# A change to a kernel

A Trainium2 kernel in raw Bass. Each change is traced through the code before it is run; then its result is given, and at the end why.

## The kernel

This version passes the check below. Parts that the changes do not touch are left out, as marked.

~~~python
from contextlib import ExitStack
import concourse.bass as bass
from concourse import mybir
F32 = mybir.dt.float32
BF16 = mybir.dt.bfloat16
I32 = mybir.dt.int32
U32 = mybir.dt.uint32
U8 = mybir.dt.uint8
ALU = mybir.AluOpType
ACT = mybir.ActivationFunctionType
AX = mybir.AxisListType.X
D = 256
H = 16
HD = 16
NB = 2
S = 512
SK = 1024
FK = 256
NT = NB * S // 128
# ... lines 20 to 39 left out
class Steps:
    def __init__(self, sem, n=0):
        self.sem, self.n = sem, n
    def up(self):
        self.n += 1
        return self.sem, 1
    def now(self):
        return self.sem, self.n
def build(nc, A, out):
# ... lines 49 to 51 left out
    def sem(name):
        if name not in made:
            made[name] = ctx.enter_context(nc.semaphore(name))
        return made[name]
    def sb(name, shape, dt):
        return ctx.enter_context(nc.sbuf_tensor(name, shape, dt))
    X = sb("X", [128, NT, D], F32)
    XT = sb("XT", [128, 2, NT * 128], F32)
    CT = sb("CT", [128, 2 * SK], F32)
# ... lines 61 to 84 left out
    W = sb("W", [128, 8 * SLOT], F32)
# ... lines 86 to 99 left out
    KMg = W[:, a0 + 3072:a0 + 4096]
    SMg = W[:, a0 + 4096:a0 + 5120]
    PTg = W[:, a0 + 5120:a0 + 6144]
    NRg = W[:, a0 + 7168:a0 + 8192].rearrange("p (t c) -> p t c", c=D)
# ... lines 104 to 115 stand in the diff
    BS = W[:, 16384:17408].bitcast(BF16)
    b1r = W[0:32, 15360:15488]
    ident = sb("ident", [128, 128], F32)
    upper = sb("upper", [128, 128], BF16)
    onesb = sb("onesb", [128, 128], BF16)
# ... lines 121 to 126 stand in the diff
    NW = sb("NW", [128, 5, 32], F32)
    rlf = sb("rlf", [128, 4, 4], F32)
    hm = sb("hm", [128, 8], F32)
    nmx = sb("nmx", [128, 1], F32)
# ... lines 131 to 136 left out
    LG = sb("LG", [128, NT, 8], F32)
# ... lines 138 to 165 left out
    PS = ctx.enter_context(nc.psum_tensor("PS", [128, 8, 512], F32))
# ... lines 167 to 172 left out
    o_v = out[0:NB * S, :].rearrange("(t p) c -> p t c", p=128)
    ctx_v = A["ctxT"].rearrange("(k p) (b n) -> p k b n", p=128, b=NB)
    def bb(ap, n):
        return ap.unsqueeze(len(ap.shape)).to_broadcast(list(ap.shape) + [n])
    def row_bc(ap):
        return ap.rearrange("(a n) -> a n", a=1).to_broadcast([128, ap.shape[0]])
# ... lines 179 to 200 left out
    def bank_uses():
        six, seven = [], []
        after = (["close1", "project1", "rows0_1", "x1_0", "q1_0"], ["rows1_1"])
        for l in range(NB):
# ... lines 205 to 220 left out
        return {6: ordered(six), 7: ordered(seven)}
    USES = bank_uses()
    HEADS_W = (2, 3, 0, 1, 6, 7, 4, 5)
    ROWS_TURN, LOGITS = (7, 1), (7, 2)
# ... lines 225 to 232 stand in the diff
        BESIDE_E[(1, *place)] = BESIDE_E.get((1, *place), []) + jobs
    LATE_COUNTS = {(2, 2): 0, (2, 3): 0, (3, 0): 0, (3, 1): 3, (3, 2): 4, (3, 3): 4, (4, 0): 3, (4, 1): 2}
    LATE_TOPS = {}
    waiting = [(s, i) for s in (4, 5) for i in range(8)]
    for place, count in LATE_COUNTS.items():
        LATE_TOPS[place], waiting = waiting[:count], waiting[count:]
    TURN_3 = 3
    PIECES = {0: (1, 1, 1, 2), 1: (3, 1, 1, 0), 2: (4, 2, 3, 3)}
    def tops_of(l, n, gap):
        if l and (n, gap) in LATE_TOPS:
            return LATE_TOPS[n, gap]
        s, first = (n + 1, 4 + 2 * gap) if gap < 2 else (n + 2, 2 * gap - 4)
        return [(s, i) for i in (first, first + 1) if s < STEPS]
# ... lines 246 to 249 left out
    def ring_uses():
        m, e = [], []
        for l in range(NB):
            m += [("top", l, 0, i) for i in range(8)] + [("top", l, 1, i) for i in range(4)]
            for n in range(STEPS):
                for gap in range(4):
                    m += [("top", l, s, i) for s, i in tops_of(l, n, gap)]
                    m += BESIDE_M.get((l, n, gap), [])
# ... lines 258 to 261 left out
    def m_bank(use):
        return (M_USES[use] - 1) % 3
    def exponential_banks():
        banks, before, last, turn = {}, {}, {}, 0
        for use, n in E_USES.items():
            if use[0] == "weights" and use[2] == STEPS - 1 and use[3] % 4 > 1:
                bank = (m_bank(f"rows{use[1]}_0_1") + use[3] % 4 - 1) % 3
# ... lines 269 to 275 left out
    def m_claim(use):
        if M_USES[use] > 3:
            pe.wait_ge(sem("m_free"), M_USES[use] - 3)
        return m_bank(use)
    def e_claim(use):
        if E_BEFORE[use]:
            pe.wait_ge(sem("e_free"), E_BEFORE[use])
        return e_bank(use)
    def m_full(use):
        return sem("m_full"), M_USES[use]
    def e_full(use):
        return sem("e_full"), E_USES[use]
    def m_freed(use):
        return sem("m_free"), M_USES[use]
    def e_freed(use):
        return sem("e_free"), E_USES[use]
# ... lines 292 to 327 left out
    own = Steps(sem("dve_own"))
    pool_own = Steps(sem("pool_early"))
    def settle(v, ins):
        ins.then_inc(*v.up())
        dve.wait_ge(*v.now())
    def inverse_root_steps(v, c0, n):
# ... lines 334 to 338 left out
        for _ in range(3):
            yield
# ... lines 341 to 343 left out
    def aggregates(v, c0, srcs, come=None):
        n = len(srcs)
        for i in range(n):
# ... lines 347 to 349 left out
            yield
        dve.wait_ge(*v.now())
        for i in range(n):
            dve.bn_aggr(MV[:, c0 + i, :], ST[:, c0 + i, :]).then_inc(*v.up())
        dve.wait_ge(*v.now())
    def moments(v, c0, srcs, come=None):
        n = len(srcs)
        yield from aggregates(v, c0, srcs, come)
        yield
        yield from inverse_root_steps(v, c0, n)
        return dve.scalar_tensor_tensor(NW[:, 4, c0:c0 + n], MV[:, c0:c0 + n, 0], -1.0, NW[:, 2, c0:c0 + n], ALU.mult, ALU.mult)
    def statistics(v, name, srcs, fast=True, come=None):
        last = yield from moments(v, COLUMN[name], srcs, come)
        last.then_inc(sem(NORM_SEM[fast]), 1)
        dve.wait_ge(sem(NORM_SEM[fast]), NORMS[fast][name])
    def settle_pool(p, ins):
        ins.then_inc(*p.up())
        pool.wait_ge(*p.now())
# ... lines 368 to 403 left out
    def load_up(r):
        if r >= UPS:
            sp.wait_ge(sem("up_x"), r - UPS + 1)
        e = sp.value_load(tei[0:1, r:r + 1], min_val=0, max_val=E1 - 1)
        o = up_weights(r)
# ... lines 409 to 445 stand in the diff
    def compact(kind, f):
        return sem("compact"), ((3, 4), (7, 10), (11, 12))[kind][f]
    def spread(q, dst, kind, r, f=None):
        if f is None:
            return q.dma_start(dst[0:128:2, r::2, :], CP[64 * r:64 * r + 64, kind, :, :])
        return q.dma_start(dst[0:128:2, 2 * f + r, :], CP[64 * r:64 * r + 64, kind, f, :])
    def sp_start():
# ... lines 453 to 458 left out
        sp.dma_start(m1i, A["mask1"].rearrange("b (q p) n -> p (b q) n", p=128)).then_inc(sem("m1"), 16)
# ... lines 460 to 462 left out
        sp.wait_ge(sem("counted"), 1)
        sp.dma_start(KT[ROW_MASK:128:32, :, :].rearrange("p g (b n) -> p (g b) n", n=FK),
                     mval0[0:4, :].unsqueeze(1).to_broadcast([4, NG * NB, FK])).then_inc(sem("masked"), 16)
# ... lines 466 to 481 left out
    def pool_start():
        c = sem("consts")
        pool.memset(ident[:, :], 0.0).then_inc(c, 1)
        pool.memset(onesb[:, :], 1.0).then_inc(c, 1)
        pool.memset(upper[:, :], 1.0).then_inc(c, 1)
        pool.wait_ge(c, 3)
        pool.affine_select(out=ident[:, :], in_=ident[:, :], compare_op=ALU.not_equal, fill=1.0, base=0,
# ... lines 489 to 516 left out
        pool.iota(RB[1][:, 0, R_TOKEN:R_TOKEN + 1].bitcast(I32), pattern=[[0, 1]], base=NB * S, channel_multiplier=1
                  ).then_inc(sem("pads"), 1)
    def act_start():
# ... lines 520 to 535 left out
        act.activation(XT[:, 0, 0:512], PS[:, 2, :], ACT.Copy).then_inc(sem("xt"), 1)
# ... lines 537 to 546 left out
        act.wait_ge(sem("stats"), NORMS[True]["x0_1"])
        for i in (2, 3):
            normal_act("x0_1", i, XN[:, 4 + i, :], X[:, 4 + i, :]).then_inc(sem("xn"), 1)
        act.wait_ge(*at(0, "turned", 3))
        act.activation(XT[:, 0, 512:1024], PS[:, 3, :], ACT.Copy).then_inc(sem("xt"), 1)
# ... lines 552 to 558 stand in the diff
    def keys_compact(f):
        act.wait_ge(*at(0, "k_ps", f + 1))
        act.activation(CP[:, 0, f, :], PS[:, f, :], ACT.Identity, bias=cols[:, C_COMPACT, 2 + f:3 + f]).then_inc(sem("compact"), 1)
    def queries_compact(n, bank):
        act.wait_ge(*at(0, "q_ps", n + 1))
# ... lines 564 to 572 stand in the diff
        q.dma_start(m0i[:, 2 * i:2 * i + 2, :], A["mask0"].rearrange("(q p) n -> p q n", p=128)[:, 2 * i:2 * i + 2, :]
                    ).then_inc(sem(f"m0_{i}"), 16)
    def keys_out(g, bank):
        act.wait_ge(*at(1, "k_ps", g + 1))
        act.activation(KT[:, g, :], PS[:, bank, :], ACT.Identity, bias=cb[:, 3, g:g + 1], scale=cols[:, C_GK, g:g + 1]
# ... lines 578 to 584 left out
    def pe_start():
        def keys_half(f, b):
            for k in range(2):
                m = pe.matmul(half(f, b), WP[:, 0, k, f * 128:(f + 1) * 128], CTf[:, k, b * FK:(b + 1) * FK],
# ... lines 589 to 595 left out
        for _ in range(WARM):
            pe.matmul(PS[:, 5, 0:128], onesb[:, :], onesb[:, :], start=True, stop=True)
        pe.wait_ge(sem("wp_0"), 16)
        for b in range(NB):
# ... lines 600 to 610 left out
        values_of(1)
        pe.wait_ge(*compact(0, 1))
        pe.wait_ge(sem("wp_2"), 16)
        pe.wait_ge(*at(0, "xt", 2))
# ... lines 615 to 626 stand in the diff
        if f == 0:
            pe.wait_ge(*at(0, "xt", 4))
            pe.wait_ge(*at(0, "qt", 48))
        else:
            pe.wait_ge(sem("vals"), 2)
        projected_T(3 + f, 2, f, XT[:, :, 512:1024]).then_inc(sem("q_ps"), 1)
    def dve_start():
        v = own
# ... lines 635 to 643 left out
        dve.wait_ge(*v.now())
# ... lines 645 to 653 left out
        dve.wait_ge(*v.now())
        dve.tensor_tensor(cb[:, 2, :], cb[:, 2, :], cols[:, C_MASK, :], ALU.add).then_inc(*v.up())
        dve.tensor_scalar(cb[:, 0, :], cols[:, C_COMPACT, :], 0.25, None, ALU.mult).then_inc(sem("col_bias"), 1)
        mask0_ones(1)
        values(0)
# ... lines 659 to 672 stand in the diff
        dve.wait_ge(sem("vals_ps"), j // 2 + 1)
        dve.tensor_tensor(by_value(VV[:, j, :]), by_head(half(4 + j // 2, j)), by_head(BC[:, 0, :]), ALU.add
                          ).then_inc(sem("vals"), 1)
    def by_value(row):
        return row[:, 0:H * VW].rearrange("p (h v) -> p h v", v=VW)[:, :, 0:HD]
    def dve_wg():
        dve.wait_ge(*m_full("wg"))
        ps = PS[:, m_bank("wg"), :]
        dve.tensor_copy(b1c[:, :], ps[:, 24:56]).then_inc(sem("b1"), 1)
        dve.tensor_copy(wgs[:, :, :].rearrange("p a e -> p (a e)"), ps[:, 0:24]).then_inc(sem("m_free"), 1)
    def deviations_pool(p, name, n):
# ... lines 684 to 689 left out
        for _ in range(3):
# ... lines 691 to 696 left out
    def early_pool():
        p = pool_own
        pool.wait_ge(*m_freed("wg"))
# ... lines 700 to 702 left out
        for _ in range(4):
# ... lines 704 to 713 left out
    def pe_scores(l, s, i):
        if s == STEPS:
            return
        b, g, use = s // 4, s % 4, ("top", l, s, i)
# ... lines 718 to 723 left out
        bank = m_claim(use)
        for q in range(2):
            c = 512 * b + 128 * (2 * (i // 4) + q)
            m = pe.matmul(PS[:, bank, q * FK:(q + 1) * FK], QT[r:r + 32, g, c:c + 128],
                          KT[r:r + 32, g, b * FK:(b + 1) * FK], start=True, stop=True)
        m.then_inc(sem("m_full"), 1)
    def pe_weights(l, s, k):
        b, g, i, use = s // 4, s % 4, HEADS_W[k], ("weights", l, s, k)
# ... lines 732 to 734 left out
        bank = e_claim(use)
        pe.matmul(PS[:, bank, :], KT[r:r + 32, g, b * FK + kb * 128:b * FK + (kb + 1) * 128],
                  QT[r:r + 32, g, 512 * b:512 * (b + 1)], start=True, stop=True).then_inc(sem("e_full"), 1)
    def pe_turn_max(l, s):
        if s == STEPS:
            return
        pe.wait_ge(*m_freed(("top", l, s, 7)))
# ... lines 742 to 745 left out
    def pe_outputs(l, s, kb):
# ... lines 747 to 752 left out
        for j in range(4):
            h = 4 * g + j
            m = pe.matmul(PS[32 * j:32 * j + 32, 6, :], VV[:, 2 * b + kb, h * VW:h * VW + 32], PX[s % 2][:, 4 * kb + j, :],
                          start=(kb == 0), stop=(kb == 1), skip_group_check=True)
# ... lines 757 to 792 left out
    def turn_ring(use, rows):
        turn4(e_claim(use + "_0"), rows, 0).then_inc(sem("e_full"), 1)
        turn4(m_claim(use + "_1"), rows, 1).then_inc(sem("m_full"), 1)
# ... lines 796 to 799 left out
    def pe_beside(l, n, gap):
        if l == 0:
            if (n, gap) == (0, 1):
                pe.wait_ge(sem("wg_sq"), 1)
                bank = m_claim("wg")
                for k in range(2):
# ... lines 806 to 815 stand in the diff
            elif (n, gap) == (5, 3):
                pe.wait_ge(sem("wp_3"), 16)
                pe.wait_ge(*e_freed("close0_0"))
                pe.wait_ge(*m_freed("close0_1"))
                for j in range(2):
                    project_half(m_claim(f"project0_{j}"), j, 3, 0).then_inc(sem("m_full"), 1)
# ... lines 822 to 824 left out
            if (n, gap) == LOGITS:
                pe.wait_ge(*e_freed("rows0_0_0"))
                pe.wait_ge(*m_freed("rows0_0_1"))
                pe.wait_ge(sem("wgc"), 2)
                logits_pe(0, 0, 4, 0).then_inc(sem("logits_ps"), 1)
        else:
# ... lines 831 to 833 left out
            if (n, gap) == Q1_MADE:
                pe.wait_ge(*e_freed("x1_1_0"))
                pe.wait_ge(*m_freed("x1_1_1"))
                for j in range(2):
                    project_half(e_claim(f"q1_1_{j}"), j, 2, 1).then_inc(sem("e_full"), 1)
# ... lines 839 to 841 left out
                    turned_heads(e_claim(f"q1t1_{g}"), RB[1], g).then_inc(sem("e_full"), 1)
# ... lines 843 to 845 left out
    def pe_first():
# ... lines 847 to 849 left out
        for i in range(8):
            pe_scores(0, 0, i)
            if i == 1:
                turn_second()
            elif i in (5, 7):
# ... lines 855 to 860 stand in the diff
        pe.wait_ge(*compact(2, 1))
        pe.wait_ge(sem("vals"), 4)
    def pe_pairs(l, n, gap):
        tops = tops_of(l, n, gap)
# ... lines 865 to 898 left out
    def dve_top(l, s, i):
        use = ("top", l, s, i)
        dve.wait_ge(*m_full(use))
        q, c = 2 * (i // 4), 32 * (i % 4) + ROW_MAX
        dve.tensor_reduce(NM[:, s % 2, q:q + 2, c], PS[:, m_bank(use), :].rearrange("p (q n) -> p q n", q=2), AX, ALU.max
                          ).then_inc(sem("m_free"), 1)
# ... lines 905 to 925 left out
    def combine(v, b):
        for t in range(4 * b, 4 * b + 4):
# ... lines 928 to 930 left out
            yield
        dve.wait_ge(*v.now())
    def combined_statistics(v):
# ... lines 934 to 937 left out
        yield from deviations(v, "x1_0")
    def queries_begun(v):
        yield from gates0(v, 1)
        for t in range(4, 8):
# ... lines 942 to 944 left out
            yield
        yield from deviations(v, "x1_1")
    def queries_norm(v):
        dve.wait_ge(*e_freed("q1_1_1"))
        for j in range(4):
            dve.bn_stats(ST[:, COLUMN["q1_1"] + j, :], RW[:, j, :]).then_inc(*v.up())
            yield
        yield from deviations(v, "q1_1")
    def deviations(v, name):
        c0 = COLUMN[name]
        dve.wait_ge(*v.now())
        for i in range(c0, c0 + 4):
            dve.bn_aggr(MV[:, i, :], ST[:, i, :]).then_inc(*v.up())
        dve.wait_ge(*v.now())
        yield from inverse_root_steps(v, c0, 4)
# ... lines 960 to 968 left out
        dve_add_max(l, 0)
        dve_top(l, 1, 2)
        dve_top(l, 1, 3)
    def dve_beside(l, n, gap):
# ... lines 973 to 980 stand in the diff
                for j in range(2):
                    use, xj = f"project0_{j}", X[:, 2 * j:2 * j + 2, :]
                    dve.wait_ge(*m_full(use))
                    dve.tensor_tensor(xj, xj, PS[:, m_bank(use), :].rearrange("p (t c) -> p t c", c=D), ALU.add
                                      ).then_inc(sem("m_free"), 1)
# ... lines 986 to 1001 left out
    def dve_step(l, n, v, late, pieces=None):
        for gap in range(4):
            tops = tops_of(l, n, gap)
            for k, (s, i) in enumerate(tops):
# ... lines 1006 to 1008 left out
                if pieces is None:
                    next(late, None)
            if gap == 1 and n > 1 and not tops:
                dve_divide(l, n - 2, v)
            if gap == turn_gap(l, n) and n + 1 < STEPS:
                dve_add_max(l, n + 1)
# ... lines 1015 to 1035 stand in the diff
        use = ("weights", l, s, k)
        act.wait_ge(*e_full(use))
        if (l, s, k) == (0, 1, 6):
            act.wait_ge(*at(0, "qt", 80))
        if s >= 2 and k == 0:
            act.wait_ge(*full(6, ("outputs", l, s - 2)))
        act.activation(PX[s % 2][:, HEADS_W[k], :], PS[:, e_bank(use), :], ACT.Exp).then_inc(sem("e_free"), 1)
    def act_take_out(l, s):
        act.wait_ge(*full(6, ("outputs", l, s)))
        freed(6, act.activation(OS[:, s % 2, :], PS[:, 6, :], ACT.Copy))
    def act_xt(use, banks, b):
        for bank in banks:
            act.wait_ge(*full(bank, use))
            freed(bank, act.activation(XT[:, bank - 6, 512 * b:512 * b + 512], PS[:, bank, :], ACT.Copy))
    def act_xt_ring(use, b):
        act.wait_ge(*e_full(use + "_0"))
        act.activation(XT[:, 0, 512 * b:512 * b + 512], PS[:, e_bank(use + "_0"), :], ACT.Copy).then_inc(sem("e_free"), 1)
    def dve_xt_ring(use, b):
        dve.wait_ge(*m_full(use + "_1"))
        dve.tensor_copy(XT[:, 1, 512 * b:512 * b + 512], PS[:, m_bank(use + "_1"), :]).then_inc(sem("m_free"), 1)
# ... lines 1056 to 1058 left out
    def act_rows(l, b, fast=True):
        name = f"rows{l}_{b}"
# ... lines 1061 to 1068 left out
    def rows_taken_act(l, b):
        act.wait_ge(sem(f"rows_turned_{l}"), 2 * b + 1)
        act.activation(XT[:, 0, b * 512:(b + 1) * 512], PS[:, 0, :], ACT.Copy).then_inc(sem(f"rowsT_{l}"), 1)
    def rows_taken_dve(l, b):
        dve.wait_ge(sem(f"rows_turned_{l}"), 2 * b + 2)
        dve.tensor_copy(XT[:, 1, b * 512:(b + 1) * 512], PS[:, 1, :]).then_inc(sem(f"rowsT_{l}"), 1)
    def dve_rows(l, b):
        name = f"rows{l}_{b}"
        for i in range(4):
            normal_dve(name, i, rows_for(l, b)[i], X[:, 4 * b + i, :]).then_inc(sem("rows"), 1)
# ... lines 1079 to 1088 stand in the diff
        else:
            if (n, gap) == X1_ROWS:
                act.wait_ge(sem("stats"), NORMS[True]["x1_1"])
                for j in (2, 3):
# ... lines 1093 to 1095 left out
            if (n, gap) == Q1_MADE:
                for j in range(2):
                    use = f"q1_1_{j}"
                    act.wait_ge(*e_full(use))
                    act.activation(RW[:, 2 * j:2 * j + 2, :], PS[:, e_bank(use), :].rearrange("p (t c) -> p t c", c=D), ACT.Copy
                                   ).then_inc(sem("e_free"), 1)
# ... lines 1102 to 1110 left out
                    queries_turned(1, g, e_bank(use)).then_inc(sem("e_free"), 1)
# ... lines 1112 to 1114 left out
        for gap in range(4):
# ... lines 1116 to 1123 left out
    def pe_general(l):
# ... lines 1125 to 1140 left out
        for b in range(NB):
# ... lines 1142 to 1163 left out
            for qb in range(4):
                for h in range(H):
# ... lines 1166 to 1168 left out
                    for hf in range(2):
                        m = pe.matmul(PS[:, hf, :], QTg[:, h // 8, qb * 128:(qb + 1) * 128], KMg[:, hf * 512:(hf + 1) * 512],
# ... lines 1171 to 1189 left out
    def dve_general(l, v):
# ... lines 1191 to 1198 left out
        def normal_rows(gamma):
            whole(moments(v, 0, [half(2 + j // 2, j) for j in range(4)])).then_inc(*v.up())
            dve.wait_ge(*v.now())
# ... lines 1202 to 1207 left out
        if l == 0:
            settle(v, dve.tensor_reduce(hm[:, :], ident[:, :].rearrange("p (h d) -> p h d", d=HD), AX, ALU.add))
# ... lines 1210 to 1214 left out
        for b in range(NB):
            for qb in range(4):
                dve.wait_ge(*at(l, "g_mask", 16 * (4 * b + qb + 1)))
                dve.tensor_scalar(MBg[:, qb, :], MIg if l == 0 else MUg, 0.0, (BIG, -1.0e9)[l], ALU.is_equal, ALU.mult
# ... lines 1219 to 1238 left out
            for c in range(2):
                turn()
                if l == 1:
                    normal_rows(True)
                    dve.wait_ge(*v.now())
# ... lines 1244 to 1256 left out
            for qb in range(4):
                for h in range(H):
                    turn()
                    dve.tensor_tensor(SMg, pair(0).rearrange("p a n -> p (a n)"), MBg[:, qb, :], ALU.add).then_inc(*v.up())
                    dve.wait_ge(*v.now())
                    settle(v, dve.tensor_reduce(rl[:, 0:1], SMg, AX, ALU.max))
# ... lines 1263 to 1290 left out
        dve.wait_ge(*v.now())
        dve.wait_ge(*at(l, "g_ct", 32))
    def act_general(l):
        batch, blocks = general_turns(l)
        for b in range(NB):
# ... lines 1296 to 1299 left out
    def sp_general(l):
# ... lines 1301 to 1310 left out
        for b in range(NB):
# ... lines 1312 to 1328 left out
    def logits_dve(l, t0, nt, bank):
        n = (E0, E1)[l]
        ps, lg = PS[:, bank, 0:nt * 8].rearrange("p (t e) -> p t e", e=8)[:, :, 0:n], LG[:, t0:t0 + nt, 0:n]
        if l == 0:
            return dve.tensor_copy(lg, ps)
        return dve.tensor_tensor(lg, ps, rbb[:, :].unsqueeze(1).to_broadcast([128, nt, E1]), ALU.add)
    def first_max(v, u, lg, top):
        l, t0, nt, n, bank = ROUTINGS[u]
        r2, idx = R2[:, t0:t0 + nt, 0:n], rs[:, 2, t0:t0 + nt]
        settle(v, dve.tensor_reduce(top, lg, AX, ALU.max))
        settle(v, dve.tensor_tensor(r2, lg, bb(top, n), ALU.not_equal))
        yield
        settle(v, dve.scalar_tensor_tensor(r2, r2, 100.0, iota_e[:, 8 * (u % 2):8 * (u % 2) + n].unsqueeze(1).to_broadcast([128, nt, n]), ALU.mult, ALU.add))
        settle(v, dve.tensor_reduce(idx, r2, AX, ALU.min))
        yield
        return r2, bb(idx, n)
    def choose_experts(v, u):
        l, t0, nt, n, bank = ROUTINGS[u]
        ts = slice(t0, t0 + nt)
        lg, m1, m2 = LG[:, ts, 0:n], rs[:, 0, ts], rs[:, 1, ts]
        r2, idx = yield from first_max(v, u, lg, m1)
        if l == 0:
            dve.tensor_tensor(OHb[:, 0, ts, :], r2, idx, ALU.is_equal).then_inc(sem("onehot"), 1)
            dve.tensor_tensor(lg, lg, bb(m1, n), ALU.subtract).then_inc(sem("lg"), 1)
            yield
            return
        for b in range(NB):
            dve.tensor_copy(OB1[b][:, :, R_FIRST], rs[:, 2, 4 * b:4 * b + 4]).then_inc(*v.up())
        o1, o2, rest = OHb[:, 0, :, 0:n], OHb[:, 1, :, 0:n], RK[:, :, 0:n]
        settle(v, dve.tensor_tensor(o1, r2, idx, ALU.is_equal))
        settle(v, dve.scalar_tensor_tensor(rest, o1, BIG, lg, ALU.mult, ALU.add))
        yield
        r2, idx = yield from first_max(v, u, rest, m2)
        settle(v, dve.tensor_tensor(o2, r2, idx, ALU.is_equal))
        dve.tensor_tensor(OHb[:, 2, :, 0:n], o1, o2, ALU.add).then_inc(sem("onehot"), 1)
        dve.tensor_tensor(rs[:, 3, :], m2, m1, ALU.subtract).then_inc(sem("lg"), 1)
        yield
    def gates_act(u):
        l, t0, nt, n, bank = ROUTINGS[u]
# ... lines 1368 to 1372 left out
    def gates0(v, u):
        l, t0, nt, n, bank = ROUTINGS[u]
        dve.wait_ge(sem("ex"), u + 1)
        settle(v, dve.tensor_reduce(rs[:, 5, t0:t0 + nt], R1[:, t0:t0 + nt, :], AX, ALU.add))
        settle(v, dve.reciprocal(gw[:, 0, t0:t0 + nt], rs[:, 5, t0:t0 + nt]))
        yield
    def gates1(v):
# ... lines 1380 to 1383 left out
        for b in range(NB):
# ... lines 1385 to 1387 left out
    def ranks_pe(u):
        l, t0, nt, n, bank = ROUTINGS[u]
        pe.wait_ge(sem("onehot"), u + 1)
        oh = OHb[:, 2 * l, t0:t0 + nt, 0:n]
        pe.matmul(PS[:, bank, 64:64 + nt * n], upper[:, :], oh, start=True, stop=False, skip_group_check=True)
        for d in range(1, nt):
            pe.matmul(PS[:, bank, 64 + d * n:64 + nt * n], onesb[:, :], oh[:, 0:nt - d, :], start=False, stop=(d == nt - 1),
                      skip_group_check=True)
        for t in range(nt):
            m = pe.matmul(PS[:, bank, 192:192 + n], onesb[:, :], oh[:, t, :], start=(t == 0), stop=(t == nt - 1))
        return m
    def places0(v, u, raised):
        l, t0, nt, n, bank = ROUTINGS[u]
# ... lines 1401 to 1403 left out
        settle(v, dve.tensor_reduce(rank, r2, AX, ALU.add))
        yield
# ... lines 1406 to 1411 left out
        dve.tensor_reduce(ne[:, u, 0:1], PS[:, bank, 192:192 + n], AX, ALU.max).then_inc(raised[0], 1)
        dve.wait_ge(*raised)
        yield
# ... lines 1415 to 1422 left out
        yield
    def places1(v, raised):
        l, t0, nt, n, bank = ROUTINGS[2]
        tl, base, ends, first = ne[:, 1, 0:n], ne[:, 2, 0:n], ne[:, 3, 0:n], ne[:, 0, 0:n]
        c8 = nt8[:, 0:n, 0:8]
        settle(v, dve.tensor_tensor(c8, bb(PS[:, bank, 192:192 + n], 8), iota_j[:, :].unsqueeze(1).to_broadcast([128, n, 8]), ALU.is_gt))
        settle(v, dve.tensor_reduce(tl, c8, AX, ALU.add))
        yield
        settle(v, dve.tensor_tensor_scan(ends, one8[:, 0:n], tl, 0.0, ALU.mult, ALU.add))
        settle(v, dve.tensor_tensor(base, ends, tl, ALU.subtract))
        settle(v, dve.tensor_scalar(first, base, 128.0, None, ALU.mult))
        yield
        rk = RK[:, :, 0:n]
        dve.tensor_tensor(rk, PS[:, bank, 64:64 + nt * n].rearrange("p (t e) -> p t e", e=n),
                          first.unsqueeze(1).to_broadcast([128, nt, n]), ALU.add).then_inc(raised[0], 1)
        dve.wait_ge(*raised)
        for c in range(2):
            settle(v, dve.tensor_tensor(R2[:, :, 0:n], rk, OHb[:, c, :, 0:n], ALU.mult))
            settle(v, dve.tensor_reduce(posf[:, c, :], R2[:, :, 0:n], AX, ALU.add))
            dve.tensor_copy(posi[:, c, :], posf[:, c, :]).then_inc(sem("pos"), 1)
            yield
    def tables1(v):
# ... lines 1445 to 1448 left out
        settle(v, dve.tensor_reduce(tef[:, :], t3, AX, ALU.add))
        settle(v, dve.tensor_scalar(tef[:, :], tef[:, :], -1.0, None, ALU.add))
        yield
        some, more = ne[:, 1, 0:1], ne[:, 1, 1:2]
        dve.tensor_scalar(some, ends[:, n - 1:n], COUNTS1[0] + 0.5, None, ALU.is_gt).then_inc(*v.up())
        settle(v, dve.tensor_scalar(more, ends[:, n - 1:n], COUNTS1[1] + 0.5, None, ALU.is_gt))
        dve.tensor_tensor(way[:, 0:1], some, more, ALU.add).then_inc(*v.up())
        dve.wait_ge(*v.now())
        dve.tensor_copy(tei[:, :], tef[:, :]).then_inc(sem("tiles"), 1)
        yield
    def scatter(u):
        l, t0, nt, n, bank = ROUTINGS[u]
# ... lines 1461 to 1470 left out
    def scatter_rows(l, c, t):
        off = bass.IndirectOffsetOnAxis(ap=posi[:, c, t:t + 1].bitcast(U32), axis=0)
        return pool.indirect_dma_start(xs1 if l else xs, off, (OB1[t // 4] if l else OB[:, t // 4, :, :])[:, t % 4, :], None)
    def tokens1():
        for b in range(NB):
# ... lines 1476 to 1482 left out
    def ffn0_pe(tiles, beside, mid=lambda i: None, half=lambda i, part: None, begun=lambda: None):
# ... lines 1484 to 1490 left out
        def up(i):
            pe.wait_ge(sem("xs_ready"), i + 1)
            if i < E0:
                pe.wait_ge(*at(0, f"w_{i}", 32))
            if i > 1:
                pe.wait_ge(sem("gelu"), NJ0 * (i - 1))
            for j in range(NJ0):
                if j == NJ0 // 2:
                    half(i, "up")
                for k in range(2):
                    o = expert(i) + k * F0 + j * 128
                    m = pe.matmul(PS[:, up_bank(i), j * 128:(j + 1) * 128], W[:, o:o + 128], XS0[:, i % 2, k, :],
                                  start=(k == 0), stop=(k == 1))
            m.then_inc(sem("up"), 1)
        def down(i):
# ... lines 1506 to 1515 left out
            pe.matmul(PS[:, bk, 0:D], onesb[:, :], BS[:, o:o + D], start=False, stop=True).then_inc(sem("down"), 1)
        first, last = tiles[0], tiles[-1]
        turn_x(first)
        begun()
        for i in tiles:
# ... lines 1521 to 1524 left out
            if i > first:
# ... lines 1526 to 1528 left out
    def ffn0_act(tiles, beside):
        def take_y(i):
# ... lines 1531 to 1533 left out
            act.activation(YO0[:, i % 2, :], PS[:, 3 + i % 2, 0:D], ACT.Copy).then_inc(sem("y_out"), 1)
        first, last = tiles[0], tiles[-1]
        for i in tiles:
            act.wait_ge(sem("up"), i + 1)
# ... lines 1538 to 1543 left out
            if i > first:
# ... lines 1545 to 1551 left out
                dve.wait_ge(sem("up"), i - 1)
# ... lines 1553 to 1564 left out
    def gather0(t, places, ntile):
        off = bass.IndirectOffsetOnAxis(ap=places.bitcast(U32), axis=0)
        return pool.indirect_dma_start(OB[:, t // 4, t % 4, :], None, ys[0:ntile * 128, :], off)
    def ffn0_sp(tiles, come):
# ... lines 1569 to 1577 left out
        first, last = tiles[0], tiles[-1]
        for i in range(first, first + 3):
            load_x(i)
        for i in tiles:
            if i > first:
# ... lines 1583 to 1591 left out
    CHUNKS = NB * NJ1
# ... lines 1593 to 1604 left out
    def shared_down(n):
# ... lines 1606 to 1610 left out
        for t in range(4):
            m = pe.matmul(half(4 + t // 2, t), HS[:, n % 2, t * 128:(t + 1) * 128], W[:, o:o + D],
                          start=(j == 0 and t % 2 == 0), stop=(j == NJ1 - 1), skip_group_check=True)
# ... lines 1614 to 1621 left out
    def shared_act(beside):
        for n in range(CHUNKS):
# ... lines 1624 to 1628 left out
            if r < 128:
                act.activation(UC[0:r, :], PS[64:64 + r, bank, :], ACT.Copy).then_inc(sem("silu"), 1)
# ... lines 1631 to 1651 left out
    SHARED = {"up_g": CHUNKS, "up_u": CHUNKS - NB, "silu": silus(CHUNKS - 1), "mul": CHUNKS, "down1": CHUNKS}
# ... lines 1653 to 1668 left out
        gate, up, rest = UPS_BANKS[r % 2]
        for bank, blocks, mark in ((gate, (0, 128, 256, 384), "up_g"), (up, (640, 768, 896, 1024), "up_u"),
                                   (rest, (512, 1280, 1152), "up_x")):
# ... lines 1672 to 1691 left out
    def act_silu(r):
        gate, up, rest = UPS_BANKS[r % 2]
# ... lines 1694 to 1700 left out
        act.activation(UC1[:, r % 2, :], PS[64:128, rest, 128:256], ACT.Copy).then_inc(sem("silu"), 1)
    def dve_mul(r):
        gate, up, rest = UPS_BANKS[r % 2]
# ... lines 1704 to 1719 left out
    def start_fast_dve():
        v = own
        dve_start()
        def beside(i):
            if i == 1:
                dve.wait_ge(*at(0, "turned", 4))
                dve.tensor_copy(XT[:, 1, 512:1024], PS[:, 6, :]).then_inc(sem("xt"), 1)
            elif i in (3, 5):
# ... lines 1728 to 1734 stand in the diff
        e.wait_ge(sem("over"), 1)
        over = e.value_load(way[0:1, 1:2], min_val=0, max_val=1)
        again = (again_pe, lambda: again_dve(v), again_act, again_pool, again_sp)[i]
        second = (second_pe, lambda: second_dve(Steps(v.sem, v.n)), second_act, lambda: second_pool(TILES0), second_sp)[i]
# ... lines 1739 to 1777 left out
                logits_pe(0, 4, 4, 5).then_inc(sem("logits_ps"), 1)
# ... lines 1779 to 1836 left out
    def again_pe():
# ... lines 1838 to 1849 left out
        for n in range(12):
# ... lines 1851 to 1858 left out
            for q in range(2):
                c = 128 * (2 * (i // 4) + q)
                m = pe.matmul(PS[:, 0, q * FK:(q + 1) * FK], QT[r:r + 32, g, c:c + 128], KT[r:r + 32, g, 0:FK],
# ... lines 1862 to 1864 left out
    def second_pe():
# ... lines 1866 to 1871 left out
        pe.wait_ge(*m_freed("rows1_0_1"))
# ... lines 1873 to 1890 left out
    def fast_dve():
        v = Steps(sem("dve_fast"))
        empty = iter(())
# ... lines 1894 to 1896 left out
        def rows_early():
            dve.wait_ge(*m_freed("project0_1"))
            yield from statistics(v, "rows0_0", rows_of(0))
            yield from dve_rows(0, 0)
        rows = rows_early()
        dve.wait_ge(sem("x_bo"), NT)
        for s in range(4, 8):
            dve_step(0, s, v, rows if s == 6 else empty, ROWS_PIECES if s == 6 else None)
            if s == 5:
                for _ in range(ROWS_BEGUN):
# ... lines 1907 to 1909 left out
        dve.wait_ge(sem("logits_ps"), 1)
# ... lines 1911 to 1922 left out
        def beside(i):
            if i == 0:
                for j in range(2):
                    dve.wait_ge(sem(f"free{6 + j}"), USES[6 + j]["project1"])
                for _ in range(5):
# ... lines 1928 to 1933 left out
                dve.wait_ge(sem("logits_ps"), 2)
# ... lines 1935 to 1952 left out
            elif i == 9:
                settle(v, dve.tensor_scalar(masked1[:, :, :], masked1[:, :, :], 0.0, -1.0e30, ALU.is_equal, ALU.mult))
# ... lines 1955 to 1978 left out
    def again_dve(v):
# ... lines 1980 to 1985 left out
        dve.wait_ge(*v.now())
# ... lines 1987 to 1993 left out
        for n in range(12):
# ... lines 1995 to 2003 left out
            dve.tensor_reduce(NM[:, g, q:q + 2, c], PS[:, 0, :].rearrange("p (q n) -> p q n", q=2), AX, ALU.max
                              ).then_inc(sem("again_xt"), 1)
    def second_dve(v):
        empty = iter(())
        def rows_early():
            yield from statistics(v, "rows1_0", rows_of(0))
            yield from dve_rows(1, 0)
        begun, norm = queries_begun(v), queries_norm(v)
        for s in range(8):
            late = begun if s < X1_ROWS[0] + 1 and s < 2 else rows_early() if s == 6 else norm
            pieces = PIECES.get(s)
            dve_step(1, s, v, late, pieces)
            if pieces:
                continue
            whole(late)
# ... lines 2019 to 2043 left out
    def values_taken(n):
        act.wait_ge(sem("nv_ps"), n + 1)
        act.activation(NV[:, 2 * n:2 * n + 2, :], PS[:, 3 + n, :].rearrange("p (t c) -> p t c", c=D), ACT.Copy
# ... lines 2047 to 2094 left out
    def again_act():
# ... lines 2096 to 2103 left out
        act.activation(XT[:, 0, 0:512], PS[:, 6, :], ACT.Copy).then_inc(sem("again_xt"), 1)
# ... lines 2105 to 2149 left out
    def experts_sp(ntile):
# ... lines 2151 to 2156 left out
        sp.dma_start(out[NB * S:, :], pad).then_inc(sem("begun"), 16)
        sp.dma_start(xs1.rearrange("(t p) c -> p t c", p=128),
                     RB[1][:, 0, 0:ROW1].unsqueeze(1).to_broadcast([128, TILES1, ROW1])).then_inc(sem("wz"), 16)
    def fast_sp():
# ... lines 2161 to 2168 left out
        sp.wait_ge(*m_freed("project0_1"))
# ... lines 2170 to 2184 left out
    def general_pe():
# ... lines 2186 to 2188 left out
        for b in range(NB):
            turn_rows(0, b)
            pe.wait_ge(sem("rowsT_0"), 2 * b + 2)
            logits_pe(0, 4 * b, 4, ROUTINGS[b][4]).then_inc(sem("logits_ps"), 1)
# ... lines 2193 to 2197 left out
        for b in range(NB):
# ... lines 2199 to 2204 left out
        for b in range(NB):
# ... lines 2206 to 2209 left out
            logits_pe(1, 4 * b, 4, 7).then_inc(sem("logits_ps"), 1)
# ... lines 2211 to 2213 left out
    def general_dve():
        v = Steps(sem("dve_general"))
        dve.wait_ge(*m_full(("top", 0, 5, 3)))
# ... lines 2217 to 2225 left out
        def front(l, b):
            whole(statistics(v, f"rows{l}_{b}", rows_of(b), False))
            rows_taken_dve(l, b)
            dve.wait_ge(sem("logits_ps"), 2 * l + b + 1)
# ... lines 2230 to 2237 left out
        for b in range(NB):
# ... lines 2239 to 2243 left out
        for b in range(NB):
# ... lines 2245 to 2249 left out
        for b in range(NB):
# ... lines 2251 to 2257 left out
    def general_act():
        act.wait_ge(sem("g_start"), 1)
        act_general(0)
        for b in range(NB):
# ... lines 2262 to 2265 left out
        for b in range(NB):
            act_x1(b, False)
            act.wait_ge(*at(1, "turned", 2 * b + 1))
            act.activation(XT[:, 0, 512 * b:512 * b + 512], PS[:, 6, :], ACT.Copy).then_inc(sem("xt"), 1)
        act_general(1)
        for b in range(NB):
# ... lines 2272 to 2299 left out
    def routed(e, i, counts):
        e.wait_ge(sem("tiles"), 1)
        if len(counts) == 1:
            tiles1(counts[0])[i]()
            return
        few = e.value_load(way[0:1, 0:1], min_val=0, max_val=2)
        with e.If(few == 0):
            tiles1(counts[0])[i]()
        with e.Else():
            with e.If(few == 1):
                tiles1(counts[1])[i]()
            with e.Else():
                tiles1(counts[2])[i]()
    def tiles1(n):
# ... lines 2314 to 2352 left out
        def dve_way():
# ... lines 2354 to 2359 left out
            def take_slots(r):
                row, mine = XL[:, r % 2, :], slots[:, r, 1:2]
                settle(v, dve.tensor_scalar(mine, row[:, R_FIRST:R_FIRST + 1], tef[:, r:r + 1], None, ALU.is_equal))
# ... lines 2363 to 2376 left out
        def pool_way():
            pool.wait_ge(sem("begun"), 48)
            for r in range(n):
# ... lines 2380 to 2382 left out
                off = bass.IndirectOffsetOnAxis(ap=slots[:, r, 0:1].bitcast(U32), axis=0)
# ... lines 2384 to 2404 left out
    def branch(flag, known, one, none):
        for i, e in enumerate(engines):
            e.wait_ge(*known)
            v = e.value_load(flag, min_val=0, max_val=1)
# ... lines 2409 to 2414 left out
    branch(flags[0:1, 0:1], (sem("flag"), 1), (fast_pe, fast_dve, fast_act, fast_pool, fast_sp),
# ... lines 2416 to 2435 left out
def laid_out(i, np):
    c = np.ascontiguousarray
    a = {
        "x": c(i["x"]).reshape(NB * S, D),
        "ctxT": c(i["ctx_1024"].transpose(2, 0, 1)).reshape(D, NB * SK),
        "mask0": c(i["mask_1x1xSxS2_ik0"]).reshape(S, SK),
# ... lines 2442 to 2461 left out
def kernel(**inputs):
    import numpy as np
    import concourse.bacc as bacc
    from concourse.bass_utils import run_bass_kernel_spmd
    nc = bacc.Bacc("TRN2", target_bir_lowering=False, num_devices=1)
    arrays = laid_out({k: np.asarray(v) for k, v in inputs.items()}, np)
    aps = {n: nc.dram_tensor("in_" + n, v.shape, mybir.dt.from_np(v.dtype), kind="ExternalInput").ap()
           for n, v in arrays.items()}
    out = nc.dram_tensor("out", [NB * S + 128, D], F32, kind="ExternalOutput").ap()
    build(nc, aps, out)
    r = run_bass_kernel_spmd(nc, [{"in_" + n: v for n, v in arrays.items()}], core_ids=[0])
    return r.results[0]["out"][:NB * S].reshape(NB, S, D)
~~~

## The check

Each version is built for the chip and then run in the instruction-level simulator with its race detector on. The run must end, and the outputs must be finite and agree with the reference within bounds. A version can fail by a data race, a semaphore race, a deadlock, NaN or inf, wrong values, a read of memory that it has not written, or a refusal by the build. The simulator fills memory that was never written with NaN and refuses most reads of bytes that still belong to an earlier tile.

## Change 1, to the kernel above

~~~diff
--- before.py
+++ after.py
@@ -104,12 +104,14 @@
     MIg = W[:, a0 + 8192:a0 + 9216].bitcast(I32)
     MUg = W[:, a0 + 8192:a0 + 8448].bitcast(U8)
     m0i = W[:, 0:4096].bitcast(I32).rearrange("p (q n) -> p q n", q=4)
-    mu0 = W[:, 4096:6144].bitcast(BF16).rearrange("p (q n) -> p q n", q=4)
-    mu1 = W[:, 9216:13312].bitcast(BF16).rearrange("p (q n) -> p q n", q=8)
+    m0w = W[:, 0:4096].bitcast(U32).rearrange("p (q n) -> p q n", q=4)
+    mu0 = W[:, 4096:4608].bitcast(BF16).rearrange("p (q n) -> p q n", q=4)
+    mu1 = W[:, 9216:10240].bitcast(BF16).rearrange("p (q n) -> p q n", q=8)
     m1i = W[:, 13312:15360].bitcast(U8).rearrange("p (q n) -> p q n", q=8)
+    m1w = W[:, 13312:15360].bitcast(U32).rearrange("p (q n) -> p q n", q=8)
     masked1 = sb("masked1", [128, 2, FK], F32)
     mc = [W[:, 6144:6400].rearrange("p (q n) -> p q n", q=1), masked1[:, :, :]]
-    mt = [W[:, 6400:6656], W[:, 6656:6912]]
+    mt = [W[:, 6400:6656].rearrange("p (q n) -> p q n", q=1), W[:, 6656:7168].rearrange("p (q n) -> p q n", q=2)]
     bsf = W[0:8, a0 + 14336:a0 + 14592]
     bsp = W[0:8, a0 + 14592:a0 + 14976].bitcast(BF16).rearrange("p (s n) -> p s n", s=3)
     BSZ = W[:, 16384:17408]
@@ -121,6 +123,8 @@
     b1c = sb("b1c", [128, 32], F32)
     flags = sb("flags", [128, 2], I32)
     fsum = sb("fsum", [128, 12], F32)
+    first = sb("first", [128, 12], F32)
+    firstb = sb("firstb", [128, 12], BF16)
     junk = sb("junk", [128, 1], F32)
     MV = sb("MV", [128, 32, 2], F32)
     ST = sb("ST", [128, 32, 6], F32)
@@ -225,8 +229,7 @@
     ROWS_BEGUN, ROWS_PIECES = 0, (2, 2, 1, 4)
     X1_ROWS, X1_TURN, Q1_MADE, Q1_ROWS = (1, 1), (1, 2), (1, 3), (2, 3)
     LATE_HEADS = ((3, 0), (3, 0), (3, 3), (4, 2))
-    BESIDE_M = {(0, 0, 1): ["wg"], (0, 1, 1): ["count0_0"], (0, 1, 3): ["count0_1"], (0, 2, 1): ["count1_0"],
-                (0, 2, 3): ["count1_1"], (0, 5, 1): ["close0_1"], (0, 5, 3): ["project0_0", "project0_1"],
+    BESIDE_M = {(0, 0, 1): ["wg"], (0, 1, 1): ["counts"], (0, 3, 1): ["first_keys"], (0, 5, 1): ["close0_1"], (0, 5, 3): ["project0_0", "project0_1"],
                 (0, *ROWS_TURN): ["rows0_0_1"], (1, *X1_TURN): ["x1_1_1"], (1, 7, 1): ["rows1_0_1"]}
     BESIDE_E = {(0, 5, 1): ["close0_0"], (0, *ROWS_TURN): ["rows0_0_0"], (1, *X1_TURN): ["x1_1_0"], (1, 7, 1): ["rows1_0_0"]}
     for place, jobs in [(Q1_MADE, ["q1_1_0", "q1_1_1"])] + [(LATE_HEADS[g], [f"q1t1_{g}"]) for g in range(NG)]:
@@ -409,37 +412,50 @@
         sp.dma_start(W[:, o:o + 4 * F1].rearrange("p (k n) -> p k n", k=2),
                      A["rguT"][bass.ds(e, 1), :, :].rearrange("a (k p) n -> p (a k) n", p=128)
                      ).then_inc(sem(f"up_w_{r % UPS}"), 16)
-    def key_counts_half(bank, b, mu, hf):
+    def key_counts(bank, c, mu, q0):
         for q in range(4):
-            m = pe.matmul(PS[:, bank, :], onesb[:, :], mu[:, b * 4 + q, hf * 512:(hf + 1) * 512],
-                          start=(q == 0), stop=(q == 3))
+            m = pe.matmul(PS[:, bank, c:c + FK], onesb[:, :], mu[:, q0 + q, :], start=(q == 0), stop=(q == 3))
         return m
-    def key_counts_pe(b, mu):
-        key_counts_half(6, b, mu, 0)
-        return key_counts_half(7, b, mu, 1)
-    def key_counts_dve(n, c):
-        flat = PS[:, 6:8, :].rearrange("p a n -> p (a n)")
-        dve.tensor_reduce(fsum[:, n:n + 1], flat[:, 0:3 * FK], AX, ALU.add).then_inc(sem("counted"), 1)
-        dve.tensor_copy(c, flat[:, 3 * FK:SK]).then_inc(sem("counted"), 1)
-    def key_counts_rest(v, n, c, u):
-        some, left, both = fsum[:, n:n + 1], fsum[:, 4 + n:5 + n], fsum[:, 7:8]
+    def keys_alike(v, c, u, n0):
+        n = c.shape[1]
+        some, left = fsum[:, n0:n0 + n], fsum[:, 4 + n0:4 + n0 + n]
         dve.tensor_scalar(u, c, -1.0, 512.0, ALU.mult, ALU.add).then_inc(*v.up())
         settle(v, dve.tensor_reduce(left, c, AX, ALU.add))
         yield
         settle(v, dve.tensor_tensor(u, u, c, ALU.mult))
-        settle(v, dve.tensor_reduce(fsum[:, 3:4], u, AX, ALU.add))
+        settle(v, dve.tensor_reduce(some, u, AX, ALU.add))
         yield
-        settle(v, dve.tensor_tensor(some, some, fsum[:, 3:4], ALU.add))
         settle(v, dve.tensor_scalar(some, some, 0.0, None, ALU.is_equal))
-        yield
         settle(v, dve.tensor_scalar(left, left, 0.0, None, ALU.is_gt))
         settle(v, dve.tensor_tensor(some, some, left, ALU.mult))
-        if n:
-            settle(v, dve.tensor_tensor(both, both, some, ALU.mult))
-        else:
-            settle(v, dve.tensor_copy(both, some))
-        if n == 2:
-            dve.tensor_copy(flags[:, 0:1], both).then_inc(sem("flag"), 1)
+        yield
+    def first_keys0(v, q):
+        dve.tensor_reduce(first[:, q:q + 1], m0w[:, q, 0:SK - FK], AX, ALU.max).then_inc(*v.up())
+    def first_keys1(v, b):
+        dve.tensor_reduce(first[:, 4 + 4 * b:8 + 4 * b], m1w[:, 4 * b:4 * b + 4, 0:(SK - FK) // 4], AX, ALU.max).then_inc(*v.up())
+    def keys0_late(v):
+        for q in (2, 3):
+            first_keys0(v, q)
+            yield
+        yield from keys_alike(v, mc[0], mt[0], 0)
+    def keys1_late(v):
+        dve.wait_ge(sem("m1"), 16)
+        for b in range(NB):
+            first_keys1(v, b)
+            yield
+        dve.wait_ge(*m_freed("counts"))
+        dve.wait_ge(*v.now())
+        dve.tensor_scalar(firstb[:, :], first[:, :], 0.0, None, ALU.not_equal).then_inc(sem("first_keys"), 1)
+        yield
+        yield from keys_alike(v, mc[1], mt[1], 1)
+    def keys_known(v):
+        dve.wait_ge(*m_full("first_keys"))
+        dve.tensor_reduce(fsum[:, 3:4], PS[:, m_bank("first_keys"), 0:12], AX, ALU.add).then_inc(sem("m_free"), 1)
+        dve.wait_ge(*m_freed("first_keys"))
+        settle(v, dve.tensor_scalar(fsum[:, 3:4], fsum[:, 3:4], 0.0, None, ALU.is_equal))
+        for n in range(3):
+            settle(v, dve.tensor_tensor(fsum[:, 3:4], fsum[:, 3:4], fsum[:, n:n + 1], ALU.mult))
+        dve.tensor_copy(flags[:, 0:1], fsum[:, 3:4]).then_inc(sem("flag"), 1)
     def mask_keys(g):
         kt = KT[:, g, :].rearrange("p (b n) -> p b n", b=NB)
         dve.scalar_tensor_tensor(kt, masked1[:, :, :], cols[:, C_MASK, 0:1], kt, ALU.mult, ALU.add).then_inc(sem("masked"), 1)
@@ -552,7 +568,7 @@
         act.wait_ge(sem("m1"), 16)
         for f in range(2):
             queries_compact(2 + f, 3 + f)
-            mask_cast(2 * f, 2 * f + 2)
+            mask_cast(f)
     def preset(dst, constant):
         zeros = NM[:, :, :, :].rearrange("p i q n -> p (i q n)").rearrange("p (g n) -> p g n", g=2)
         act.activation(dst, zeros, ACT.Identity, bias=cols[:, constant, 0:1]).then_inc(sem("compact"), 1)
@@ -564,9 +580,8 @@
         f = n % 2
         act.activation(CP[:, 1 + n // 2, f, :], PS[:, bank, :], ACT.Identity, bias=cb[:, 0, f:f + 1], scale=0.25
                        ).then_inc(sem("compact"), 1)
-    def mask_cast(q0, q1):
-        for q in range(q0, q1):
-            act.activation(mu1[:, q, :], m1i[:, q, :], ACT.Copy).then_inc(sem("mu1"), 1)
+    def mask_cast(b):
+        act.activation(mu1[:, 4 * b:4 * b + 4, :], m1i[:, 4 * b:4 * b + 4, SK - FK:SK], ACT.Copy).then_inc(sem("mu1"), 1)
     def load_keys0(q, b):
         q.dma_start(CTf[:, :, b * FK:(b + 1) * FK], ctx_v[:, :, b, SK - FK:SK]).then_inc(sem(f"ct_{b}"), 16)
     def load_mask0(q, i):
@@ -615,12 +630,11 @@
         projected_T(0, 2, 0, XT[:, :, 0:512]).then_inc(sem("q_ps"), 1)
         values_of(2)
         pe.wait_ge(sem("mu0"), 2)
-        key_counts_pe(0, mu0).then_inc(sem("count"), 1)
+        key_counts(7, FK, mu0, 0).then_inc(sem("count"), 1)
         projected_T(1, 2, 1, XT[:, :, 0:512]).then_inc(sem("q_ps"), 1)
         values_of(3)
     def turn_second():
         pe.wait_ge(*at(0, "xn", 8))
-        pe.wait_ge(sem("counted"), 3)
         for k, bank in ((0, 3), (1, 6)):
             turn4(bank, [XN[:, 4 + j, :] for j in range(4)], k).then_inc(sem("turned"), 1)
     def queries_second(f):
@@ -659,14 +673,17 @@
         values(1)
         dve.wait_ge(sem("count"), 1)
         dve.tensor_scalar(mval0, PS[:, 7, FK:2 * FK], 0.0, -1.0e30, ALU.is_equal, ALU.mult).then_inc(sem("counted"), 1)
-        key_counts_dve(0, mc[0][:, 0, :])
+        dve.tensor_copy(mc[0][:, 0, :], PS[:, 7, FK:2 * FK]).then_inc(sem("counted"), 1)
+        first_keys0(v, 0)
         dve.wait_ge(sem("stats"), NORMS[True]["x0_1"])
         dve.wait_ge(sem("aggregated"), 4)
         for i in (0, 1):
             normal_dve("x0_1", i, XN[:, 4 + i, :], X[:, 4 + i, :]).then_inc(sem("xn"), 1)
+        first_keys0(v, 1)
     def mask0_ones(i):
         dve.wait_ge(sem(f"m0_{i}"), 16)
-        dve.tensor_scalar(mu0[:, 2 * i:2 * i + 2, :], m0i[:, 2 * i:2 * i + 2, :], 0.0, None, ALU.not_equal).then_inc(sem("mu0"), 1)
+        dve.tensor_scalar(mu0[:, 2 * i:2 * i + 2, :], m0i[:, 2 * i:2 * i + 2, SK - FK:SK], 0.0, None, ALU.not_equal
+                          ).then_inc(sem("mu0"), 1)
     def values(j):
         if j == 0:
             dve.wait_ge(*at(0, "bc", 32))
@@ -806,10 +823,16 @@
                     pe.matmul(PS[:, bank, k * 8:(k + 1) * 8], wrT[:, k * 128:(k + 1) * 128], wgT[:, :], start=True, stop=True)
                 pe.matmul(PS[:, bank, 16:24], ones16[:, :], wgq[:, :], start=True, stop=True)
                 pe.transpose(PS[:, bank, 24:56], b1r, ident[0:32, 0:32]).then_inc(sem("m_full"), 1)
-            elif n in (1, 2) and gap in (1, 3):
-                pe.wait_ge(sem("mu1"), 4 * n)
-                bank = m_claim(f"count{n - 1}_{gap // 2}")
-                key_counts_half(bank, n - 1, mu1, gap // 2).then_inc(sem("m_full"), 1)
+            elif (n, gap) == (1, 1):
+                pe.wait_ge(sem("mu1"), NB)
+                bank = m_claim("counts")
+                for b in range(NB):
+                    m = key_counts(bank, b * FK, mu1, 4 * b)
+                m.then_inc(sem("m_full"), 1)
+            elif (n, gap) == (3, 1):
+                pe.wait_ge(sem("first_keys"), 1)
+                pe.matmul(PS[:, m_claim("first_keys"), 0:12], onesb[:, :], firstb[:, :], start=True, stop=True
+                          ).then_inc(sem("m_full"), 1)
             elif (n, gap) == (5, 1):
                 pe.wait_ge(sem("free7"), USES[7][("turned", 0, 3)])
                 turn_ring("close0", rows_for(0, 0))
@@ -855,6 +878,7 @@
                 queries_second(i // 2 - 2)
         pe_scores(0, 1, 0)
         pe_scores(0, 1, 1)
+        pe.wait_ge(sem("counted"), 2)
         pe_turn_max(0, 0)
         pe_scores(0, 1, 2)
         pe_scores(0, 1, 3)
@@ -973,8 +997,12 @@
         if l == 0:
             if (n, gap) == (0, 1):
                 dve_wg()
-            elif n in (1, 2) and gap in (1, 3):
-                dve_counts(n - 1, gap // 2)
+            elif (n, gap) == (1, 1):
+                dve.wait_ge(*m_full("counts"))
+                dve.tensor_copy(masked1[:, :, :], PS[:, m_bank("counts"), :].rearrange("p (b n) -> p b n", b=NB)
+                                ).then_inc(sem("m_free"), 1)
+            elif (n, gap) == (3, 1):
+                keys_known(own)
             elif (n, gap) == (5, 1):
                 dve_xt_ring("close0", 0)
             elif (n, gap) == (5, 3):
@@ -1015,21 +1043,6 @@
             for _ in range(pieces[gap] if pieces else 0):
                 next(late, None)
             dve_beside(l, n, gap)
-    def dve_counts(b, hf):
-        use = f"count{b}_{hf}"
-        dve.wait_ge(*m_full(use))
-        ps = PS[:, m_bank(use), :]
-        if hf == 0:
-            dve.tensor_reduce(fsum[:, 8 + b:9 + b], ps, AX, ALU.add).then_inc(sem("m_free"), 1)
-        else:
-            dve.tensor_reduce(fsum[:, 10 + b:11 + b], ps[:, 0:FK], AX, ALU.add).then_inc(sem("counts_own"), 1)
-            dve.tensor_copy(masked1[:, b, :], ps[:, FK:2 * FK]).then_inc(sem("m_free"), 1)
-    def counts_rest(v, b):
-        dve.wait_ge(sem("counts_own"), b + 1)
-        dve.wait_ge(*m_freed(f"count{b}_1"))
-        settle(v, dve.tensor_tensor(fsum[:, 1 + b:2 + b], fsum[:, 8 + b:9 + b], fsum[:, 10 + b:11 + b], ALU.add))
-        yield
-        yield from key_counts_rest(v, 1 + b, masked1[:, b, :], mt[1])
     def full_free(bank, use):
         return sem(f"free{bank}"), USES[bank][use]
     def act_weights(l, s, k):
@@ -1079,10 +1092,7 @@
             yield
     def act_beside(l, n, gap):
         if l == 0:
-            if n < 2 and gap in (0, 2):
-                q = 4 + 2 * n + gap // 2
-                mask_cast(q, q + 1)
-            elif (n, gap) == (5, 1):
+            if (n, gap) == (5, 1):
                 act_xt_ring("close0", 0)
             elif (n, gap) == ROWS_TURN:
                 act_xt_ring("rows0_0", 0)
@@ -1728,7 +1738,7 @@
                 values(2 + i // 4)
         dve_first(0, beside)
         for s in range(4):
-            late = counts_rest(v, s - 2) if s > 1 else key_counts_rest(v, 0, mc[0][:, 0, :], mt[0]) if s else iter(())
+            late = keys0_late(v) if s == 1 else keys1_late(v) if s == 2 else iter(())
             dve_step(0, s, v, late)
             whole(late)
     def fork(e, i, v=None):
~~~

### Trace

1. The diff, hunk by hunk.
 - Views: `m0w`, `m1w` are U32 views of the masks. `mu0`, `mu1` shrink to 256 keys per row block. `mt[0]`, `mt[1]` become 3-D, the second ending at W column 7168 instead of 6912.
 - `first` [128,12] F32 and `firstb` BF16 are new.
 - `BESIDE_M` loses four `count*` uses and gains `counts` at (1,1) and `first_keys` at (3,1).
 - `key_counts`, `keys_alike`, `first_keys0/1`, `keys0_late`, `keys1_late`, `keys_known` replace the old count helpers.
 - `mask_cast(b)` handles four blocks at once; the casts in `act_beside` go.
 - PE start: the count goes to bank 7, columns 256:512. `turn_second` loses `counted` 3; `pe_first` gains `counted` 2.
 - `dve_start`, `mask0_ones`, `pe_beside`, `dve_beside` and the `late` choice follow; `dve_counts` and `counts_rest` go.

2. Shapes. `m0w` has 4096/4 = 1024 words per q and is read at 0:768. `m1w` has 2048/8 = 256 words per q and is read at 0:192, which is 768 bytes. `first_keys1` with b = 0, 1 writes columns 4:8 and 8:12; `first_keys0` writes 0..3 over q = 0,1 in `dve_start` and q = 2,3 in `keys0_late`. All 12 are written before `firstb`. A max over unsigned words in fp32 keeps nonzero nonzero, as the Trainium skill (VectorE) says integers are converted and lose exactness only above 2^24. This closes.

3. `keys_alike` widths. For `mc[0]`, n = 1 gives `some` column 0 and `left` column 4. For `mc[1]`, n = 2 gives columns 1:3 and 5:7. `mt[1]` is 512 words, [128,2,256], matching `masked1`. Column 3 is kept for `keys_known`, which multiplies in columns 0, 1, 2. Columns 6912:7168 of W are newly used; other views there are in lines left out, so nothing is claimed about them.

4. Does any DVE read lack a wait? `first_keys0(v, 0)` only increments `own`; `keys1_late` waits on `v.now()` before `firstb`. It also waits on `m_freed("counts")`, incremented by the copy into `masked1`. `keys_known` waits on `m_full("first_keys")`, reduces, then waits on its own `m_free`. Closed by those lines.

5. Could the new waits lock? `mask_cast(f)` runs for f = 0, 1 after `act.wait_ge(sem("m1"), 16)`, so `mu1` reaches 2 = NB. `counted` gets two increments, from `mval0` and from the `mc[0]` copy, both in `dve_start`, before `dve_first`. `first_keys` is raised in step 2's `late`, while PE waits for it at (3,1). DVE finishes step 2 without needing PE's (3,1). No cycle in the printed lines. Bank 6 is no longer read by counts, so `turn_second` can drop its wait; bank 7's reads are covered by `counted` 2 ahead of `pe_turn_max`.

6. Does the M ring keep its banks? `m_bank` is `(M_USES[use] - 1) % 3`, so the number of uses before a given one fixes its bank. In layer 0 the tops are 8 + 4 at the start and two per gap while `s < STEPS`: 64 in all, 8 steps of 8, the last pair being (7, 6..7) at (6,1). Besides, before and including `rows0_0_1`:
 - before: wg, four counts, close0_1, two projects, rows0_0_1 = 9, so use 73, bank 72 % 3 = 0;
 - after: wg, counts, first_keys, close0_1, two projects, rows0_0_1 = 7, so use 71, bank 70 % 3 = 1.
 The rows bank moves from 0 to 1. In layer 1, with 66 more uses, `rows1_0_1` was use 139 (bank 0) and is now 137 (bank 1).

7. Does anything assume bank 0 there? `logits_pe(0, 0, 4, 0)` at LOGITS = (7,2) writes its last argument's bank; the same argument elsewhere is `ROUTINGS[b][4]`, unpacked as `bank`. So the logits go to bank 0 as a constant.
 The exponent banks follow the ring: for step 7 and `use[3] % 4 > 1`, `bank = (m_bank("rows0_0_1") + k % 4 - 1) % 3`.
 - before: k = 2, 6 take bank 1 and k = 3, 7 take bank 2, leaving bank 0 for the logits;
 - after: k = 2, 6 take (1+1)%3 = 2 and k = 3, 7 take (1+2)%3 = 0.
 So weights (0,7,3) and (0,7,7) now share bank 0 with the logits.

8. Is that sharing ordered? The logits wait on `e_freed("rows0_0_0")` and `m_freed("rows0_0_1")`, both for uses at (7,1), and on `wgc`. Step 7's weights belong to step 7, since `dve_add_max(l, n + 1)` prepares step n+1's maxima during step n. With eight weights over four gaps, k = 7 falls towards the end, about (7,3); the exact gap is in lines left out.
 `pe_weights` for k = 7 does only `e_claim`, which waits on `e_free`, raised by ACT. No `m_free` or logits consumption by DVE is in it. DVE reads the logits only after its whole step loop: `dve.wait_ge(sem("logits_ps"), 1)`.
 If k = 7 is issued after the logits, PE writes all 512 columns of bank 0 with `start=True` over logits that DVE has yet to read, and nothing orders that write with DVE's read. If it is issued just before, ACT's `Exp` read of bank 0 is not covered by `e_freed("rows0_0_0")` unless k = 7 precedes that use in the E order. The first reading is the likelier one.

9. What is the kind of the failure? The Trainium skill (PSUM) says two engines on one bank and quadrant at once is a collision even at different columns, and a matmul without an ordering wait gives no stall. Here the bytes overlap too: PE writes bank 0 while DVE reads columns 0:32 for `LG`, and ACT reads the weights there. The race detector sees unordered accesses. Wrong logits would follow, but the race comes with it.

10. Forecast. The masks' new checks, the `mt[1]` growth and the semaphore counts close as far as the printed lines show. The removal of two net M uses turns the ring by one, so the fixed logits bank 0 falls on the bank borrowed by weights k = 3 and k = 7 of step 7. The expected first failure is a data race on PSUM bank 0 at the end of layer 0; wrong values are the second possibility.

Verdict before the run: it fails with a data race (chance of passing: 9 in 100).

### Result

The version failed with a data race.

~~~text
PsumBankConflict: PSUM bank conflict (core 0): Activation READ(PS) and the earlier PE WRITE(PS) both use PSUM bank 0, partitions 0-31, and nothing orders them: the earlier instruction is PE instruction #417 and engine Activation is only synchronized with PE instructions through #409.
Prior Instruction I-1203 :  PE Matmult out=[dt.float32@PS_set+24:[[4096, 128], [1, 8]]] in=[dt.float32@WGC_set+8:[[16, 128], [1, 8]], dt.float32@XT_set+1408:[[2048, 128], [1, 128]]] start_tensor_calc=False stop_tensor_calc=True tile_size=(128, 128) tile_position=(0, 0)  update:S[logits_ps]++1
Current Instruction I-27655 : ACT Activation wait:S[e_full]>=66 out=[dt.float32@W_set+26112:[[34816, 128], [1, 512]]] in=[dt.float32@PS_set:[[4096, 128], [1, 512]], 0, 1, 0] func=ActivationFunctionType.Exp  update:S[e_free]++1
~~~

## Trying a fix

Steps 6 to 8 found this, in step 8's second reading: `e_full` 66 is the last weights use, k = 7, already issued by PE #409. ACT's `Exp` reads bank 0 unordered with logits write #417. The M ring needs two more uses to restore its turn modulo three.

~~~diff
--- before.py
+++ after.py
@@ -230,5 +230,6 @@
     X1_ROWS, X1_TURN, Q1_MADE, Q1_ROWS = (1, 1), (1, 2), (1, 3), (2, 3)
     LATE_HEADS = ((3, 0), (3, 0), (3, 3), (4, 2))
-    BESIDE_M = {(0, 0, 1): ["wg"], (0, 1, 1): ["counts"], (0, 3, 1): ["first_keys"], (0, 5, 1): ["close0_1"], (0, 5, 3): ["project0_0", "project0_1"],
+    BESIDE_M = {(0, 0, 1): ["wg"], (0, 1, 1): ["counts_0", "counts_1"], (0, 3, 1): ["first_keys_0", "first_keys_1"],
+                (0, 5, 1): ["close0_1"], (0, 5, 3): ["project0_0", "project0_1"],
                 (0, *ROWS_TURN): ["rows0_0_1"], (1, *X1_TURN): ["x1_1_1"], (1, 7, 1): ["rows1_0_1"]}
     BESIDE_E = {(0, 5, 1): ["close0_0"], (0, *ROWS_TURN): ["rows0_0_0"], (1, *X1_TURN): ["x1_1_0"], (1, 7, 1): ["rows1_0_0"]}
@@ -444,5 +445,5 @@
             first_keys1(v, b)
             yield
-        dve.wait_ge(*m_freed("counts"))
+        dve.wait_ge(*m_freed("counts_1"))
         dve.wait_ge(*v.now())
         dve.tensor_scalar(firstb[:, :], first[:, :], 0.0, None, ALU.not_equal).then_inc(sem("first_keys"), 1)
@@ -450,7 +451,10 @@
         yield from keys_alike(v, mc[1], mt[1], 1)
     def keys_known(v):
-        dve.wait_ge(*m_full("first_keys"))
-        dve.tensor_reduce(fsum[:, 3:4], PS[:, m_bank("first_keys"), 0:12], AX, ALU.add).then_inc(sem("m_free"), 1)
-        dve.wait_ge(*m_freed("first_keys"))
+        for j in range(2):
+            use = f"first_keys_{j}"
+            dve.wait_ge(*m_full(use))
+            dve.tensor_reduce(fsum[:, 8 + j:9 + j], PS[:, m_bank(use), 0:6], AX, ALU.add).then_inc(sem("m_free"), 1)
+        dve.wait_ge(*m_freed("first_keys_1"))
+        settle(v, dve.tensor_tensor(fsum[:, 3:4], fsum[:, 8:9], fsum[:, 9:10], ALU.add))
         settle(v, dve.tensor_scalar(fsum[:, 3:4], fsum[:, 3:4], 0.0, None, ALU.is_equal))
         for n in range(3):
@@ -826,12 +830,11 @@
             elif (n, gap) == (1, 1):
                 pe.wait_ge(sem("mu1"), NB)
-                bank = m_claim("counts")
                 for b in range(NB):
-                    m = key_counts(bank, b * FK, mu1, 4 * b)
-                m.then_inc(sem("m_full"), 1)
+                    key_counts(m_claim(f"counts_{b}"), 0, mu1, 4 * b).then_inc(sem("m_full"), 1)
             elif (n, gap) == (3, 1):
                 pe.wait_ge(sem("first_keys"), 1)
-                pe.matmul(PS[:, m_claim("first_keys"), 0:12], onesb[:, :], firstb[:, :], start=True, stop=True
-                          ).then_inc(sem("m_full"), 1)
+                for j in range(2):
+                    pe.matmul(PS[:, m_claim(f"first_keys_{j}"), 0:6], onesb[:, :], firstb[:, 6 * j:6 * j + 6], start=True, stop=True
+                              ).then_inc(sem("m_full"), 1)
             elif (n, gap) == (5, 1):
                 pe.wait_ge(sem("free7"), USES[7][("turned", 0, 3)])
@@ -999,7 +1002,8 @@
                 dve_wg()
             elif (n, gap) == (1, 1):
-                dve.wait_ge(*m_full("counts"))
-                dve.tensor_copy(masked1[:, :, :], PS[:, m_bank("counts"), :].rearrange("p (b n) -> p b n", b=NB)
-                                ).then_inc(sem("m_free"), 1)
+                for b in range(NB):
+                    use = f"counts_{b}"
+                    dve.wait_ge(*m_full(use))
+                    dve.tensor_copy(masked1[:, b, :], PS[:, m_bank(use), 0:FK]).then_inc(sem("m_free"), 1)
             elif (n, gap) == (3, 1):
                 keys_known(own)
~~~

The besides up to `rows0_0_1` are nine again, so it is use 73 on bank 0, and k = 3 and 7 return to bank 2, away from the logits. Layer 1's turn returns too. Two claims at one gap follow the pattern of `project0_0` and `project0_1`, so a lock is unlikely. The main risks are an overlap of the longer `mt[1]` with a left-out view and a later fault that the race hid. Chance of passing: 82 in 100.

The patched version passed the check.

The passing run bears out the restored turn, which the count gives: nine other uses again, `rows0_0_1` on bank 0. The patch cures the fault; it gives up the shared bank for both mask counts and the single 12-column sum. It was not run on a chip. "needs two more uses" is too strict, since one fewer also restores the turn. That use 66 is k = 7 rests on left-out lines. `logits_pe(0, 0, 4, 0)` still has a constant bank to mend.

## Why change 1 failed

The deciding rule is the code's own bank arithmetic, `(M_USES[use] - 1) % 3`. Before the change, the constant bank belonged to `rows0_0_1`, whose release the logits wait for, and the borrowed weights lay on the other two banks. A chip could be harmed too: the Trainium skill on PSUM says that such accesses at the same time raise `PSUM_COLLISION`, and the logits could overwrite unread scores.

The trace in hindsight. Steps 6 and 7 decided it, and the recount agrees with both.

Step 8 went wrong in calling a write after the logits "the likelier one". The message puts the matmul that feeds the `Exp` at or before PE #409 and the logits at #417, so the other branch held. Step 8 rested there on left-out lines. Its guess that k = 7 falls at "about (7,3)" was wrong too, since that matmul came before the logits of gap (7,2).

Step 9's "PE writes bank 0 while DVE reads columns 0:32" is not the reported pair, which is a PE logits write and an ACT read. The patched version keeps the `mt[1]` of step 3, reaching W word 7168, and the check found nothing wrong with it; the left-out views remain unseen.

To carry over. When a change adds or drops uses of a rotating PSUM ring, recount modulo the ring size the bank of each later use that fixed-bank code relies on, then check that the waits before the fixed write cover the read of every new sharer that comes before it, and that a sharer written later waits for the fixed write's reader.
